# Linear cross-attention, residual and capacity-limited top-2 mixture of experts

A Trainium2 kernel in raw Bass, and a series of changes to it. Each change is traced through the code, then its result is given.

The first phase walks sixteen 512-token chunks through staggered steps: normalise, project queries, keys and values, form a masked state per batch, add the attention output to `x`, and compute router logits. The tensor engine ranks tokens per expert and the vector engine computes their places. The residual rows are stored to `out` by the sync queue and scattered to `slots` by the GPSIMD queue. The second phase loads each expert's 1280 slots, turns them in five groups of 256, runs two split-precision products around a ReLU, scales by the gate and adds the rows into `out` by indirect DMA. Explicit semaphores order the engines, `after(engine, sem, number)` waits for a count of `number + 1`, and many buffers are rings of two to eight places.

## The inputs

The reference program's inputs, by name, type and shape:

~~~text
x: float32 [128, 64, 128]
ctx_1024: float32 [128, 64, 128]
L0_xattn_Wq: float32 [128, 128]
L0_xattn_bq: float32 [128]
L0_xattn_Wk: float32 [128, 128]
L0_xattn_bk: float32 [128]
L0_xattn_Wv: float32 [128, 128]
L0_xattn_bv: float32 [128]
L0_ffn_W_router: float32 [8, 128]
L0_ffn_b_router: float32 [8]
L0_ffn_experts_inter: float32 [8, 128, 512]
L0_ffn_experts_out: float32 [8, 512, 128]
~~~

## The kernel

This version passes the check below. Parts that the changes do not touch are left out, as marked.

~~~python
import concourse.bass as bass
from concourse import mybir
from contextlib import ExitStack
F32 = mybir.dt.float32
F32R = mybir.dt.float32r
BF16 = mybir.dt.bfloat16
I32 = mybir.dt.int32
U32 = mybir.dt.uint32
ALU = mybir.AluOpType
ACT = mybir.ActivationFunctionType
AX = mybir.AxisListType
P = 128
BATCHES, SEQ, D = 128, 64, 128
HEADS, HD = 16, 8
EXPERTS, INNER, TOP_K = 8, 512, 2
TOKENS = BATCHES * SEQ
CAPACITY = -(-TOKENS * 5 // (EXPERTS * 4))
TILES = TOKENS // P
G = 4
CHUNKS = TILES // G
TOK = G * P
SLOTS = EXPERTS * CAPACITY
SLOT_TILES = CAPACITY // P
ROW_GATE, ROW_TOKEN, ROW = D, D + EXPERTS, D + EXPERTS + 8
PARTS = ROW // 16
NO_SLOT = 16384
LN_EPS, L2_EPS = 1e-5, 1e-12
RING = 6
ROWS_RING = 8
PLACES_RING = 4
IT = INNER // P
UNITS = [(0, 1), (1, 1)] + [(c, 2) for c in range(2, CHUNKS, 2)]
LAST = len(UNITS) - 1
DUO = 2 * G
UNASKED = SLOT_TILES * EXPERTS // TOP_K * 9 // 8
POOL_SUMS = (2, 3)
PAIR = 2
GROUPS = SLOT_TILES // PAIR
ALL_GROUPS = EXPERTS * GROUPS
PG = PAIR * P
STEPS = range(-1, CHUNKS + 3)
def valid(chunk):
    return 0 <= chunk < CHUNKS
def after(engine, sem, number):
    if number >= 0:
        engine.wait_ge(sem, number + 1)
def unit_of(chunk):
    return chunk if chunk < 2 else chunk // 2 + 1
def scatters(u):
    return UNITS[u][1] * G * TOP_K
def unasked(u):
    return min(max(UNASKED - UNITS[u][0] * G, 0) * TOP_K, scatters(u))
def may_be_full(u):
    return unasked(u) < scatters(u)
def first_half(s):
    return next((u for u, (first, number) in enumerate(UNITS) if first + number + 1 == s), None)
def second_half(s):
    return first_half(s - 1)
def tiles(u):
    first, number = UNITS[u]
    return slice(first % 2 * G, first % 2 * G + number * G)
class Local:
    def __init__(self, engine, sem):
        self.engine, self.sem, self.count, self.named = engine, sem, 0, {}
    def add(self, instruction, name=None):
        instruction.then_inc(self.sem, 1)
        self.count += 1
        self.named[name] = self.count
    def wait(self, name=None):
        self.engine.wait_ge(self.sem, self.named[name] if name else self.count)
def build(nc, x, ctx_t, wq_t, bq, wkv_t, bkv, wr_t, br, w_in, w_out, out, slots):
    with ExitStack() as stack:
        def sb(name, shape, dt=F32):
            return stack.enter_context(nc.sbuf_tensor(name, shape, dt))
        def sem(name):
            return stack.enter_context(nc.semaphore(name))
# ... lines 77 to 153 left out
        ps0, ps1, ps2, ps3 = [stack.enter_context(nc.psum_tensor(f"ps{i}", [P, 1024], F32)) for i in range(4)]
# ... lines 155 to 162 left out
        HALF = IT * PG // 2
        def output_at(i):
            return 0 if i == 1 else i - 2 if i > 2 else -1
        def turned(t):
            e, g = t // GROUPS, t % GROUPS
            u = e * (GROUPS + 1) + g + (g >= 2)
            return ps2[:, 512 * (u % 2):512 * (u % 2) + PG]
        def centred(e):
            return (ps0, ps1, ps2)[min(e, 2)][:, 0:INNER]
# ... lines 172 to 211 left out
        def norms_of(s):
            return slice(0 if valid(s + 1) else 1, 2 if valid(s - 2) else 1)
        block = stack.enter_context(nc.Block())
        @block.sync
        def _(sp):
            def load(u):
                first, number = UNITS[u]
                last, b = first + number - 1, first % RING
                if last >= RING:
                    after(sp, x1_made, last - RING)
                    after(sp, kv_projected, last - RING)
                if u > 0:
                    sp.dma_start(x_sb[:, b:b + number], x_q[first // 2][:, first % 2:first % 2 + number]) \
                        .then_inc(x_loaded[u], 16)
                sp.dma_start(ct_sb[:, b:b + number, :], ctx_t[:, first * TOK:(first + number) * TOK]
                             .rearrange("d (k t) -> d k t", k=number)).then_inc(ct_loaded[u], 16)
            def store(u):
                if u is None:
                    return
                first, number = UNITS[u]
                b = first % ROWS_RING
                after(sp, place_ready, u)
                sp.dma_start(out_q[first // 2][:, first % 2:first % 2 + number], rows[:, b:b + number]) \
                    .then_inc(x1_stored[u], 16)
            def load_weights(e):
                par = e % 2
                sp.dma_start(wi_sb[:, par, :], w_in[e]).then_inc(weights_loaded[par], 16)
                sp.dma_start(wo_sb[:, par, :].rearrange("p (t h) -> p t h", t=IT),
                             w_out[e].rearrange("p (t h) -> p t h", t=IT)).then_inc(weights_loaded[par], 16)
            def load_slots(e):
                par = e % 2
                sp.dma_start(xg[:, par, 0:PAIR, :], slots_e[e][:, 0:PAIR, :]).then_inc(xg_begun[par], 16)
                sp.dma_start(xg[:, par, PAIR:SLOT_TILES, :], slots_e[e][:, PAIR:SLOT_TILES, :]) \
                    .then_inc(xg_loaded[par], 16)
# ... lines 246 to 266 left out
            for e in range(2, EXPERTS):
# ... lines 268 to 270 left out
                after(sp, gates_made, e - 2)
                sp.wait_ge(rows_added[e % 2], 16 * SLOT_TILES * (e // 2))
                load_slots(e)
        @block.gpsimd
        def _(pool):
# ... lines 276 to 290 left out
            def sum_squares(s):
                squares = sq[:, :, :, :].rearrange("p g a (h i) -> p (g a h) i", i=HD)
                sums_of = ss[:, :, :, :].rearrange("p g a h -> p (g a h)")
                after(pool, kv_squared, s)
                order.add(pool.tensor_tensor(fours[:, :, :], squares[:, :, 0:4], squares[:, :, 4:8], ALU.add))
                order.wait()
                order.add(pool.tensor_tensor(twos[:, :, :], fours[:, :, 0:2], fours[:, :, 2:4], ALU.add))
                order.wait()
                after(pool, kv_rooted, s - 1)
                order.add(pool.tensor_tensor(sums_of, twos[:, :, 0], twos[:, :, 1], ALU.add))
                order.wait()
                pool.tensor_scalar(sums_of, sums_of, L2_EPS * L2_EPS, None, ALU.max).then_inc(norms_ready, 1)
            pool.memset(ones[:, :], 1.0).then_inc(ones_made, 1)
            order.add(pool.memset(bkv_rows[:, :], 0.0))
            order.add(pool.memset(ident[:, :], 0.0))
# ... lines 306 to 358 left out
            def scatter(u, begin, end):
                first, number = UNITS[u]
                for j in range(begin, end):
                    c = first + j // (G * TOP_K)
                    if j % 2 == 0:
                        keep_pace(u, j // 2)
                    pool.indirect_dma_start(
                        slots[:, :], bass.IndirectOffsetOnAxis(ap=place_no[:, u % PLACES_RING, j:j + 1], axis=0),
                        rows[:, c % ROWS_RING, j // TOP_K % G, :], None, bounds_check=SLOTS - 1, oob_is_err=False,
                    ).then_inc(rows_sent[u], 16)
            for u in range(LAST + 1):
# ... lines 370 to 372 left out
                if u < LAST and may_be_full(u):
                    least = pool.value_load(fewest[0:1, u:u + 1])
                    with pool.If(least < CAPACITY):
                        scatter(u, unasked(u), scatters(u))
                        pool.wait_ge(rows_sent[u], 16 * scatters(u))
                if u == LAST:
                    for w in range(LAST):
                        if unasked(w):
                            pool.wait_ge(rows_sent[w], 16 * unasked(w))
                    pool.wait_ge(last_counted, 1)
                    least = pool.value_load(fewest[0:1, u:u + 1])
                    with pool.If(least < CAPACITY):
                        after(pool, place_ready, u)
# ... lines 386 to 388 left out
                    with pool.Else():
                        pool.sem_inc(slots_ready, 1)
            for u in range(LAST + 1):
                pool.wait_ge(x1_stored[u], 16)
            pool.wait_ge(dummies_stored, 16)
            for e in range(EXPERTS):
                after(pool, gates_made, e)
                if e > 0:
                    pool.wait_ge(rows_added[(e - 1) % 2], 16 * SLOT_TILES * ((e - 1) // 2 + 1))
                for j in range(SLOT_TILES):
                    if j % PAIR == 0:
                        after(pool, y_made, e * GROUPS + j // PAIR)
                    pool.indirect_dma_start(
                        out_parts, bass.IndirectOffsetOnAxis(ap=token[:, e, j:j + 1], axis=0),
                        y_sb[:, e % 2, j, :], None, compute_op=ALU.add,
                    ).then_inc(rows_added[e % 2], 16)
            pool.drain()
            for b in range(2):
                pool.wait_ge(rows_added[b], 16 * SLOT_TILES * (EXPERTS // 2))
        @block.scalar
        def _(act):
            act.dma_start(x_sb[:, 0], x_q[0][:, 0]).then_inc(x_loaded[0], 16)
            act.dma_start(wq_sb[:, :], wq_t).then_inc(small_loaded, 16)
            act.dma_start(bq_sb[:, :], bq.rearrange("(p a) -> p a", a=1)).then_inc(small_loaded, 16)
            act.dma_start(wr_sb[:, :], wr_t).then_inc(small_loaded, 16)
            act.wait_ge(consts_made, 2)
            act.activation(unused[:, :], eps_sb[:, :], ACT.Sqrt)
            def roots(s):
                if valid(s + 1) or valid(s - 2):
                    after(act, var_ready, s + 1)
                    after(act, scales_ready, s)
                    act.activation(std[:, norms_of(s), :], mean_var[:, s % 2, norms_of(s), :, 1], ACT.Sqrt,
                                   bias=eps_sb[:, :]).then_inc(std_ready, 1)
            def norm1(n):
                after(act, scales_ready, n)
                after(act, x_turned, n - 2)
                for g in range(G):
                    ins = act.activation(xn[:, n % 2, g, :], x_sb[:, n % RING, g, :], ACT.Identity,
                                         scale=inv[:, (n - 1) % ROWS_RING, 0, g:g + 1], bias=shift[:, (n - 1) % 2, g:g + 1])
                ins.then_inc(x_normed, 1)
            def high_part(e, which):
                par = e % 2
                if which == 0:
                    after(act, wi_centred, e)
                    act.copy(wi_hi[:, par, :], centred(e)).then_inc(weights_high, 1)
                else:
                    act.wait_ge(weights_loaded[par], 32 * (e // 2 + 1))
                    act.copy(wo_hi[:, par, :], wo_sb[:, par, :]).then_inc(weights_high, 1)
            for s in STEPS:
# ... lines 438 to 441 left out
                if s == 0:
                    after(act, x_turned, s)
                    act.copy(xnt[:, :], ps_t).then_inc(xnt_made, 1)
                if valid(s):
                    after(act, kv_projected, s)
                    after(act, norms_ready, s - 1)
                    act.activation(sq[:, :, :, :], ps_kv, ACT.Square).then_inc(kv_squared, 1)
                if valid(s) and s > 0:
                    after(act, x_turned, s)
                    after(act, q_projected, s - 1)
                    act.copy(xnt[:, :], ps_t).then_inc(xnt_made, 1)
                if valid(s):
                    after(act, state_summed, s - 2)
                    act.copy(kvb[:, s % 2], ps_kv).then_inc(kv_copied, 1)
                    if u is None:
                        roots(s)
                if u is not None:
                    after(act, shift_ready, u)
                    act.activation(expo[:, tiles(u), :], shifted[:, tiles(u), :], ACT.Exp).then_inc(exp_ready, 1)
                    if s < CHUNKS + 2:
                        act.activation(unused[:, :], eps_sb[:, :], ACT.Sqrt)
                    if valid(s):
                        roots(s)
                if valid(l):
                    after(act, x1_turned, l)
                    after(act, logits_ready, l - 1)
                    act.copy(x1t[:, :], ps_t).then_inc(x1t_made, 1)
                if not valid(s):
                    roots(s)
                if valid(s):
                    after(act, norms_ready, s)
                    act.activation(kv_norm[:, :, :, :], ss[:, :, :, :], ACT.Sqrt).then_inc(kv_rooted, 1)
                    if s == 0:
                        norm1(n)
                    after(act, q_projected, s)
                    after(act, attended, s - 2)
                    act.activation(qt[:, s % 2, :], ps_q, ACT.Identity, bias=bq_sb[:, :]).then_inc(qt_made, 1)
                if valid(n) and s != 0:
                    norm1(n)
                if s in (CHUNKS, CHUNKS + 2):
                    for which in range(2):
                        high_part((s - CHUNKS) // 2, which)
            after(act, group_turned, 0)
            act.copy(xgt_hi[:, 0, :], turned(0)).then_inc(xgt_high, 1)
            act.wait_ge(up_half, 1)
            act.activation(hid_hi[:, 0, 0:HALF], ps0[:, 0:HALF], ACT.Relu).then_inc(high_half, 1)
            after(act, up_done, 0)
            act.activation(hid_hi[:, 0, HALF:], ps0[:, HALF:], ACT.Relu).then_inc(hid_high, 1)
            after(act, group_turned, 1)
            act.copy(xgt_hi[:, 1, :], turned(1)).then_inc(xgt_high, 1)
            for i in range(1, ALL_GROUPS + 2):
                t, y = i + 1, output_at(i)
                if 0 <= y:
                    after(act, down_done, y)
                    after(act, y_turned, y - 2)
                    act.copy(yt[:, y % 2, :], ps3[:, 512 * (y % 2):512 * (y % 2) + PG]).then_inc(yt_made, 1)
                if t < ALL_GROUPS:
                    after(act, group_turned, t)
                    after(act, up_done, t - 2)
                    act.copy(xgt_hi[:, t % 2, :], turned(t)).then_inc(xgt_high, 1)
                if 0 <= y:
                    e = y // GROUPS
                    if y % GROUPS == 0:
                        after(act, gates_made, e)
                        if e >= 2:
                            act.wait_ge(rows_added[e % 2], 16 * SLOT_TILES * (e // 2))
                    after(act, y_turned, y)
                    for q in range(PAIR):
                        j = y % GROUPS * PAIR + q
                        ins = act.activation(y_sb[:, e % 2, j, :],
                                             ps3[:, 512 * (y % 2) + PG + P * q:512 * (y % 2) + PG + P * (q + 1)],
                                             ACT.Copy, scale=gate[:, e % 2, j:j + 1])
                    ins.then_inc(y_made, 1)
                if i < ALL_GROUPS:
                    after(act, up_done, i)
                    after(act, down_done, i - 2)
                    act.activation(hid_hi[:, i % 2, :], [ps0, ps1][i % 2][:, :], ACT.Relu).then_inc(hid_high, 1)
                if i < ALL_GROUPS and i % GROUPS < 2 and 1 < i // GROUPS + 1 < EXPERTS:
                    high_part(i // GROUPS + 1, i % GROUPS)
        @block.vector
        def _(dve):
            order = Local(dve, dve_order)
            order.add(dve.memset(earlier[:, 0, :], 0.0))
            def spread(scalars, t):
                return scalars.broadcast_to([P, t.stop - t.start, EXPERTS])
            def stats(n):
                dve.wait_ge(x_loaded[unit_of(n)], 16)
                for g in range(G):
                    ins = dve.bn_stats(sums[:, (n - 1) % 2, 0, g, :], x_sb[:, n % RING, g, :])
                order.add(ins, "sums 1")
            def means(s):
                order.wait("sums 1" if valid(s + 1) else "sums 2")
                for ln in range(2)[norms_of(s)]:
                    for g in range(G):
                        ins = dve.bn_aggr(mean_var[:, s % 2, ln, g, :], sums[:, s % 2, ln, g, :])
                ins.then_inc(var_ready, 1)
            def invert(s):
                after(dve, std_ready, s + 1)
                order.add(dve.reciprocal(inv[:, s % ROWS_RING, norms_of(s), :], std[:, norms_of(s), :]), "inverse")
            def shift_means(s):
                order.wait("inverse")
                if valid(s + 1):
                    dve.scalar_tensor_tensor(shift[:, s % 2, :], mean_var[:, s % 2, 0, :, 0], -1.0,
                                             inv[:, s % ROWS_RING, 0, :], ALU.mult, ALU.mult).then_inc(scales_ready, 1)
                else:
                    dve.sem_inc(scales_ready, 1)
            def sum_squares(s):
                after(dve, kv_squared, s)
                order.add(dve.tensor_reduce(ss[:, :, :, :], sq[:, :, :, :].rearrange("p g a (h i) -> p g a h i", i=HD),
                                            AX.X, ALU.add), "squares")
            def guard_norms(s):
                order.wait("squares")
                dve.tensor_scalar(ss[:, :, :, :], ss[:, :, :, :], L2_EPS * L2_EPS, None, ALU.max).then_inc(norms_ready, 1)
            def mask_state(a):
                after(dve, state_summed, a)
                after(dve, attended, a - 1)
                dve.tensor_tensor(state[:, :, :, :].rearrange("p h g d -> p (h g) d"),
                                  ps_state.rearrange("p h g d -> p (h g) d"),
                                  head_mask[:, None, :].broadcast_to([P, 2 * G, D]),
                                  ALU.mult).then_inc(state_made, 1)
            def norm_products(s):
                after(dve, kv_rooted, s)
                order.add(dve.tensor_tensor(key_scale[:, :, :], kv_norm[:, :, 0, :], kv_norm[:, :, 1, :], ALU.mult), "norms")
            def invert_norms(s):
                order.wait("norms")
                order.add(dve.reciprocal(key_scale[:, :, :], key_scale[:, :, :]), "key scale")
            def scale_keys(s):
                after(dve, kv_copied, s)
                order.wait("key scale")
                keys = kvb[:, s % 2, :, 0, :].rearrange("p g (h i) -> p g h i", i=HD)
                dve.tensor_tensor(keys, keys, key_scale[:, :, :, None].broadcast_to([P, G, HEADS, HD]),
                                  ALU.mult).then_inc(kn_made, 1)
            def residual(a):
                after(dve, attended, a)
                if a >= ROWS_RING:
                    w = unit_of(a - ROWS_RING)
                    dve.wait_ge(x1_stored[w], 16)
                    dve.wait_ge(rows_sent[w], 16 * scatters(w))
                dve.tensor_tensor(rows[:, a % ROWS_RING, :, 0:D], x_sb[:, a % RING], ps_o, ALU.add).then_inc(x1_made, 1)
            def stats2(a):
                after(dve, x1_made, a)
                for g in range(G):
                    ins = dve.bn_stats(sums[:, a % 2, 1, g, :], rows[:, a % ROWS_RING, g, 0:D])
                order.add(ins, "sums 2")
            def inverse2(u):
                first, number = UNITS[u]
                k = (first + 2) % ROWS_RING
                return inv[:, k:k + number, 1, :]
            def by_chunk(tile):
                return tile.rearrange("p (k g) e -> p k g e", g=G)
            def scale_logits(u, part):
                first, number = UNITS[u]
                if u == LAST:
                    first, number = first + part - 1, 1
                t = slice(first % 2 * G, first % 2 * G + number * G)
                k = (first + 2) % ROWS_RING
                after(dve, logits_ready, first + number - 1)
                order.add(dve.tensor_tensor(by_chunk(scaled[:, t, :]), by_chunk(ps_logit[:, t, :]),
                                            inv[:, k:k + number, 1, :, None].broadcast_to([P, number, G, EXPERTS]),
                                            ALU.mult), "scaled")
            def experts_of(t, signal):
                order.wait("scaled")
                order.add(dve.tensor_tensor(logit[:, t, :], scaled[:, t, :], spread(br_sb[:, None, :], t), ALU.add), "logits")
                order.wait("logits")
                for g in range(t.start, t.stop):
                    ins = dve.max(best[:, g, :], logit[:, g, :])
                order.add(ins, "best")
                order.wait("best")
                ins = dve.tensor_tensor(shifted[:, t, :], logit[:, t, :], spread(best[:, t, 0:1], t), ALU.subtract)
                if signal is not None:
                    ins.then_inc(signal, 1)
                for g in range(t.start, t.stop):
                    ins = dve.max_index(best_no[:, g, :], best[:, g, :], logit[:, g, :])
                order.add(ins, "best numbers")
            def choices_of(t):
                number = t.stop - t.start
                order.wait("best numbers")
                order.add(dve.tensor_tensor(
                    chosen[:, t, :, :], best_no[:, t, 0:TOP_K, None].broadcast_to([P, number, TOP_K, EXPERTS]),
                    iota8[:, None, None, :].broadcast_to([P, number, TOP_K, EXPERTS]), ALU.is_equal), "chosen")
                order.add(dve.tensor_scalar(first_slot[:, t, :], best_no[:, t, 0:TOP_K], float(CAPACITY), float(NO_SLOT),
                                            ALU.mult, ALU.add), "first slots")
                order.wait("chosen")
                order.add(dve.tensor_tensor(either[:, t, :], chosen[:, t, 0, :], chosen[:, t, 1, :], ALU.add), "either")
            def step(s):
                n, a, l = s + 1, s - 1, s - 2
                p1, p2 = first_half(s), second_half(s)
                if p1 is not None:
                    early, late = (slice(0, G), slice(G, DUO)) if p1 == LAST else (None, tiles(p1))
                if p2 is not None:
                    first, number = UNITS[p2]
                    t, k, columns = tiles(p2), first % ROWS_RING, number * G * TOP_K
                if valid(n):
                    stats(n)
                if p2 is not None:
                    after(dve, exp_ready, p2)
                    order.wait("either")
                    dve.scalar_tensor_tensor(routed[:, t, :], expo[:, t, :], 0.0, either[:, t, :], ALU.is_gt,
                                             ALU.mult).then_inc(routed_ready, 1)
                    order.add(dve.tensor_reduce(total[:, t], expo[:, t, :], AX.X, ALU.add), "total")
                if valid(n) or valid(l):
                    means(s)
                if s == CHUNKS + 1:
                    experts_of(early, None)
                if p2 is not None:
                    after(dve, routed_ready, p2)
                    order.add(dve.tensor_reduce(in_chunk[:, :], routed[:, t, :].rearrange("p g e -> p e g"),
                                                AX.X, ALU.add), "in chunk")
                if valid(s) and s not in POOL_SUMS:
                    sum_squares(s)
                if p2 is not None:
                    order.wait("in chunk")
                    dve.tensor_tensor(earlier[:, 1 - p2 % 2, :], earlier[:, p2 % 2, :], in_chunk[:, :],
                                      ALU.add).then_inc(earlier_ready, 1)
                    order.wait("total")
                    order.add(dve.reciprocal(total[:, t], total[:, t]), "inverse total")
                elif valid(n) or valid(l):
                    invert(s)
                if valid(s) and s not in POOL_SUMS:
                    guard_norms(s)
                if p2 == LAST:
                    low_part(0, 0)
                if p2 is not None:
                    after(dve, rank_ready, p2)
                    order.add(dve.scalar_tensor_tensor(fits[:, t, :], ps_rank[:, t, :], float(CAPACITY), routed[:, t, :],
                                                       ALU.is_lt, ALU.mult), "fits")
                    if may_be_full(p2) and p2 < LAST:
                        dve.tensor_reduce(fewest[0:1, p2:p2 + 1], ps_rank[0:1, t.start + unasked(p2) // TOP_K, :],
                                          AX.X, ALU.min)
                    if valid(n) or valid(l):
                        invert(s)
                    order.wait("fits")
                    dve.scalar_tensor_tensor(place[:, t, :], ps_rank[:, t, :], -float(NO_SLOT), fits[:, t, :], ALU.add,
                                             ALU.mult).then_inc(rank_taken, 1)
                if valid(n) or valid(l):
                    shift_means(s)
                if s == CHUNKS + 1:
                    choices_of(early)
                if p2 is not None:
                    order.wait("inverse total")
                    order.add(dve.tensor_tensor(coef[:, 0:number, :], total[:, t].rearrange("p (k g) -> p k g", g=G),
                                                inverse2(p2), ALU.mult), "coef")
                if valid(a):
                    mask_state(a)
                if p2 is not None:
                    after(dve, rank_taken, p2)
                    order.add(dve.tensor_tensor(
                        place_k[:, t, :, :], chosen[:, t, :, :],
# ... lines 690 to 700 left out
                if p2 is not None:
# ... lines 702 to 704 left out
                    if p2 >= PLACES_RING:
                        dve.wait_ge(rows_sent[p2 - PLACES_RING], 16 * scatters(p2 - PLACES_RING))
                    dve.tensor_tensor(place_no[:, p2 % PLACES_RING, 0:columns],
                                      place_f[:, t, :].rearrange("p g k -> p (g k)"),
# ... lines 709 to 711 left out
                if s == CHUNKS:
                    dve.wait_ge(last_summed, 1)
                    scale_logits(LAST, 1)
                    dve.tensor_reduce(fewest[0:1, LAST:LAST + 1], ps_last[0:1, :], AX.X, ALU.min).then_inc(last_counted, 1)
                if p1 is not None:
                    scale_logits(p1, 2)
# ... lines 718 to 723 left out
                if p1 is not None:
                    choices_of(late)
            def low_part(e, which):
                par = e % 2
                after(dve, weights_high, 2 * e + which)
                if which == 0:
                    dve.tensor_tensor(wi_lo[:, par, :], centred(e), wi_hi[:, par, :].bitcast(F32),
                                      ALU.subtract).then_inc(weights_low, 1)
                else:
                    dve.tensor_tensor(wo_lo[:, par, :], wo_sb[:, par, :], wo_hi[:, par, :].bitcast(F32),
                                      ALU.subtract).then_inc(weights_low, 1)
# ... lines 735 to 742 left out
            def turned_low(t):
                after(dve, xgt_high, t)
                dve.tensor_tensor(xgt_lo[:, t % 2, :], turned(t),
                                  xgt_hi[:, t % 2, :].bitcast(F32), ALU.subtract).then_inc(xgt_low, 1)
            def gates_of(e):
                par = e % 2
                dve.wait_ge(xg_loaded[par], 16 * (e // 2 + 1))
                if e >= 2:
                    after(dve, y_made, (e - 2) * GROUPS + GROUPS - 1)
                dve.tensor_copy(gate[:, par, :], xg[:, par, :, ROW_GATE + e])
                if e == 0:
                    order.wait("filled")
                dve.copy_predicated(token[:, e, :], filled[:, e, :],
                                    xg[:, par, :, ROW_TOKEN].bitcast(I32)).then_inc(gates_made, 1)
            turned_low(0)
            low_part(0, 1)
            dve.wait_ge(high_half, 1)
            dve.scalar_tensor_tensor(hid_lo[:, 0, 0:HALF], ps0[:, 0:HALF], 0.0, hid_hi[:, 0, 0:HALF].bitcast(F32),
                                     ALU.max, ALU.subtract).then_inc(low_half, 1)
            after(dve, hid_high, 0)
            dve.scalar_tensor_tensor(hid_lo[:, 0, HALF:], ps0[:, HALF:], 0.0, hid_hi[:, 0, HALF:].bitcast(F32),
                                     ALU.max, ALU.subtract).then_inc(hid_low, 1)
            dve.wait_ge(all_summed, 1)
            order.add(dve.tensor_tensor(filled[:, :, :], slot_no[:, None, :].broadcast_to([P, EXPERTS, SLOT_TILES]),
                                        ps_count[:, :, None].broadcast_to([P, EXPERTS, SLOT_TILES]), ALU.is_lt), "filled")
            turned_low(1)
            low_part(1, 0)
            gates_of(0)
            low_part(1, 1)
            for i in range(1, ALL_GROUPS):
                t = i + 1
                if t < ALL_GROUPS:
                    turned_low(t)
                    if t % GROUPS == 1:
                        gates_of(t // GROUPS)
                after(dve, hid_high, i)
                after(dve, down_done, i - 2)
                dve.scalar_tensor_tensor(hid_lo[:, i % 2, :], [ps0, ps1][i % 2][:, :], 0.0,
                                         hid_hi[:, i % 2, :].bitcast(F32), ALU.max,
                                         ALU.subtract).then_inc(hid_low, 1)
                if i % GROUPS < 2 and 1 < i // GROUPS + 1 < EXPERTS:
                    low_part(i // GROUPS + 1, i % GROUPS)
        @block.tensor
        def _(pe):
            def idle_products(number):
                for _ in range(number):
                    pe.matmul(ps_q[:, 0:P], ones[:, :], ones[:, :], start=True, stop=True)
            pe.wait_ge(ones_made, 1)
            idle_products(52)
            pe.wait_ge(consts_made, 2)
            def centre_wi(e):
                pe.wait_ge(weights_loaded[e % 2], 32 * (e // 2 + 1))
                pe.matmul(centred(e), centre[:, :], wi_sb[:, e % 2, :], start=True, stop=True).then_inc(wi_centred, 1)
            def turn_input(n):
                after(pe, x_normed, n)
                for g in range(G):
                    ins = pe.transpose(ps_t[:, P * g:P * (g + 1)], xn[:, n % 2, g, :], ident[:, :])
                ins.then_inc(x_turned, 1)
            for s in STEPS:
                n, a, l = s + 1, s - 1, s - 2
# ... lines 803 to 824 left out
                if s == 0:
                    pe.wait_ge(small_loaded, 16 * 4)
                    pe.matmul(ps_logit[:, 0, :], centre[:, :], wr_sb[:, :], start=True, stop=True).then_inc(wr_turned, 1)
                if valid(s):
                    after(pe, xnt_made, s)
                    after(pe, qt_made, s - 1)
                    pe.matmul(ps_q, wq_sb[:, :], xnt[:, :], start=True, stop=True).then_inc(q_projected, 1)
                if valid(n):
                    if s == -1:
# ... lines 834 to 851 left out
                if u is not None:
                    after(pe, routed_ready, u)
                    t = tiles(u)
                    pe.matmul(ps_rank[:, t, :], before[:, :], routed[:, t, :], start=True, stop=False)
                    for g in range(1, t.stop - t.start):
                        pe.matmul(ps_rank[:, t.start + g:t.stop, :], ones[:, :], routed[:, t.start:t.stop - g, :],
                                  start=False, stop=False)
                    pe.matmul(ps_rank[:, t, :], ones[:, :],
                              earlier[:, u % 2, None, :].broadcast_to([P, t.stop - t.start, EXPERTS]),
                              start=False, stop=True).then_inc(rank_ready, 1)
                if s == CHUNKS:
                    after(pe, kv_copied, CHUNKS - 1)
                    centre_wi(0)
                if valid(l):
                    if l == 0:
                        pe.wait_ge(wr_ready, 1)
                    after(pe, x1t_made, l)
                    if u is not None:
                        after(pe, rank_taken, u)
                    if s == CHUNKS + 1:
                        pe.wait_ge(last_counted, 1)
                    for g in range(G):
                        ins = pe.matmul(ps_logit[:, l % 2 * G + g, :], x1t[:, P * g:P * (g + 1)], wr_mid[:, :],
                                        start=True, stop=True)
                    ins.then_inc(logits_ready, 1)
                if s == CHUNKS:
                    after(pe, earlier_ready, u)
                    pe.matmul(ps_last, ones[:, :], earlier[:, 1 - u % 2, :], start=True, stop=True).then_inc(last_summed, 1)
                if s == CHUNKS + 1:
                    after(pe, state_made, CHUNKS - 1)
                    centre_wi(1)
                    idle_products(10)
                if valid(a):
                    after(pe, qt_made, a)
                    after(pe, state_made, a)
                    after(pe, x1_made, a - 1)
                    for g in range(G):
                        for h in range(2):
                            tokens = slice(P * g + SEQ * h, P * g + SEQ * (h + 1))
                            ins = pe.matmul(ps_o[SEQ * h:SEQ * (h + 1), g, :], qt[:, a % 2, tokens], state[:, h, g, :],
                                            start=True, stop=True)
                    ins.then_inc(attended, 1)
                if s == CHUNKS:
                    idle_products(16)
                if valid(n) and n > 0:
                    if valid(l):
                        after(pe, x1t_made, l)
                    else:
                        after(pe, xnt_made, s)
                    turn_input(n)
            idle_products(5)
            def turn_back(y):
                after(pe, yt_made, y)
                after(pe, y_made, y - 2)
                for q in range(PAIR):
                    ins = pe.transpose(ps3[:, 512 * (y % 2) + PG + P * q:512 * (y % 2) + PG + P * (q + 1)],
                                       yt[:, y % 2, P * q:P * (q + 1)], ident[:, :])
                ins.then_inc(y_turned, 1)
            def turn(t):
                e, g = t // GROUPS, t % GROUPS
                if g < 2:
                    pe.wait_ge((xg_begun, xg_loaded)[g][e % 2], 16 * (e // 2 + 1))
                if g == 3 and e + 1 < EXPERTS:
                    after(pe, weights_low, 2 * (e + 1))
                else:
                    after(pe, xgt_low, t - 1 if g == 2 else t - 2)
                for q in range(PAIR):
                    ins = pe.transpose(turned(t)[:, P * q:P * (q + 1)],
                                       xg[:, e % 2, g * PAIR + q, 0:D], ident[:, :])
                ins.then_inc(group_turned, 1)
            def up(i, k):
                par = i // GROUPS % 2
                bank = [ps0, ps1][i % 2][:, PG * k:PG * (k + 1)]
                w_hi, w_lo = (w[:, par, P * k:P * (k + 1)] for w in (wi_hi, wi_lo))
                pe.matmul(bank, w_hi, xgt_hi[:, i % 2, :], start=True, stop=False)
                pe.matmul(bank, w_hi, xgt_lo[:, i % 2, :], start=False, stop=False)
                return pe.matmul(bank, w_lo, xgt_hi[:, i % 2, :], start=False, stop=True)
            def down(m, k):
                par = m // GROUPS % 2
                bank = ps3[:, 512 * (m % 2):512 * (m % 2) + PG]
                h_hi, h_lo = (h[:, m % 2, PG * k:PG * (k + 1)] for h in (hid_hi, hid_lo))
                w_hi, w_lo = (w[:, par, D * k:D * (k + 1)] for w in (wo_hi, wo_lo))
                pe.matmul(bank, w_hi, h_hi, start=(k == 0), stop=False)
                pe.matmul(bank, w_hi, h_lo, start=False, stop=False)
                return pe.matmul(bank, w_lo, h_hi, start=False, stop=(k == IT - 1))
            turn(0)
            idle_products(20)
            after(pe, weights_low, 0)
            after(pe, xgt_low, 0)
            for k in range(IT):
                ins = up(0, k)
                if k == IT // 2 - 1:
                    ins.then_inc(up_half, 1)
            ins.then_inc(up_done, 1)
            after(pe, rank_taken, LAST)
            after(pe, earlier_ready, LAST)
            pe.matmul(ps_count, ones[:, :], earlier[:, 1 - LAST % 2, :], start=True, stop=True).then_inc(all_summed, 1)
            turn(1)
            after(pe, weights_low, 1)
            for k in range(IT):
                if k == 0:
                    pe.wait_ge(low_half, 1)
                if k == IT // 2:
                    after(pe, hid_low, 0)
                ins = down(0, k)
            ins.then_inc(down_done, 1)
            for i in range(1, ALL_GROUPS + 2):
                t, m, y = i + 1, i - 1, output_at(i)
                if t < ALL_GROUPS:
                    turn(t)
                if i < ALL_GROUPS:
                    e = i // GROUPS
                    if i % GROUPS == 0:
                        after(pe, weights_low, 2 * e)
                    if i == 1:
# ... lines 967 to 969 left out
                    for k in range(IT):
                        ins = up(i, k)
                        if k == 1 and 0 <= y:
                            turn_back(y)
                    ins.then_inc(up_done, 1)
# ... lines 975 to 986 left out
def kernel(x, ctx_1024, L0_xattn_Wq, L0_xattn_bq, L0_xattn_Wk, L0_xattn_bk, L0_xattn_Wv, L0_xattn_bv,
# ... lines 988 to 1005 left out
    drams = [nc.dram_tensor(name + "_dram", a.shape, F32, kind="ExternalInput").ap() for name, a in arrays.items()]
    out = nc.dram_tensor("out_dram", (TOKENS + P, ROW), F32, kind="ExternalOutput").ap()
    slots = nc.dram_tensor("slots_dram", (SLOTS, ROW), F32).ap()
# ... lines 1009 to 1013 left out
~~~

## The check

Each version is built for the chip and then run in the instruction-level simulator with its race detector on. The run must end, and the outputs must be finite and agree with the reference within bounds. A version can fail by a data race (a PSUM bank conflict among them), a semaphore race, a deadlock, NaN or inf, wrong values, a read of memory that it has not written, or a refusal by the build. The simulator fills memory that was never written with NaN and refuses most reads of bytes that still belong to an earlier tile.

## Change 1, to the kernel above

~~~diff
--- before.py
+++ after.py
@@ -398,10 +398,16 @@
                 for j in range(SLOT_TILES):
                     if j % PAIR == 0:
                         after(pool, y_made, e * GROUPS + j // PAIR)
-                    pool.indirect_dma_start(
-                        out_parts, bass.IndirectOffsetOnAxis(ap=token[:, e, j:j + 1], axis=0),
-                        y_sb[:, e % 2, j, :], None, compute_op=ALU.add,
-                    ).then_inc(rows_added[e % 2], 16)
+                    if e == 0:
+                        pool.indirect_dma_start(
+                            out_parts, bass.IndirectOffsetOnAxis(ap=token[:, e, j:j + 1], axis=0),
+                            y_sb[:, e % 2, j, :], None,
+                        ).then_inc(rows_added[e % 2], 16)
+                    else:
+                        pool.indirect_dma_start(
+                            out_parts, bass.IndirectOffsetOnAxis(ap=token[:, e, j:j + 1], axis=0),
+                            y_sb[:, e % 2, j, :], None, compute_op=ALU.add,
+                        ).then_inc(rows_added[e % 2], 16)
             pool.drain()
             for b in range(2):
                 pool.wait_ge(rows_added[b], 16 * SLOT_TILES * (EXPERTS // 2))
@@ -499,7 +505,7 @@
                     after(act, group_turned, t)
                     after(act, up_done, t - 2)
                     act.copy(xgt_hi[:, t % 2, :], turned(t)).then_inc(xgt_high, 1)
-                if 0 <= y:
+                if GROUPS <= y:
                     e = y // GROUPS
                     if y % GROUPS == 0:
                         after(act, gates_made, e)
@@ -769,8 +775,20 @@
             low_part(1, 0)
             gates_of(0)
             low_part(1, 1)
-            for i in range(1, ALL_GROUPS):
-                t = i + 1
+            def first_outputs(y):
+                after(dve, y_turned, y)
+                for q in range(PAIR):
+                    j = y * PAIR + q
+                    ins = dve.scalar_tensor_tensor(y_sb[:, 0, j, :],
+                                                   ps3[:, 512 * (y % 2) + PG + P * q:512 * (y % 2) + PG + P * (q + 1)],
+                                                   gate[:, 0, j:j + 1], xg[:, 0, j, 0:D], ALU.mult, ALU.add)
+                ins.then_inc(y_made, 1)
+            for i in range(1, ALL_GROUPS + 2):
+                t, y = i + 1, output_at(i)
+                if 0 <= y < GROUPS:
+                    first_outputs(y)
+                if i >= ALL_GROUPS:
+                    continue
                 if t < ALL_GROUPS:
                     turned_low(t)
                     if t % GROUPS == 1:
~~~

The change has the vector engine compute expert 0's outputs in `first_outputs`, adding the row from `xg`, and makes expert 0's scatter a plain write. Two things are to be checked: whether every increment of `y_made`, now made by two engines, stands for the group its waiters take it for, and whether the write of `gate[:, 0]` in `gates_of(0)` has completed before `first_outputs` reads it.

`first_outputs` makes groups 0 to 4 at i = 1, 3, 4, 5 and 6, with one `y_made` increment each; under `if GROUPS <= y` the scalar engine starts with group 5 at i = 7. It waits there for `turn_back(5)`, issued behind `up(7, 1)`, which reads what `turned_low(7)` writes, and `turned_low(7)` stands behind `first_outputs(4)`. The counts keep group order.

In `gates_of(0)` the `tensor_copy` into `gate[:, par, :]` carries no increment; `gates_made` rises on the `copy_predicated` after it. `first_outputs(0)` reads `gate[:, 0, j:j + 1]` with `after(dve, y_turned, y)` as its own single wait. That count comes from `turn_back(0)`, behind `yt_made` and `down_done` of group 0, and `down(0, k)` needs `low_half` and `hid_low`, both raised before `gates_of(0)`.

No semaphore therefore orders the write of `gate` before its read, which is a data race. The Trainium skill (VectorE: DVE Perf Modes) measures a stale scalar between consecutive instructions and finds it gone with one instruction between them; two intervene here, so by that measurement a chip would read the new `gate`.

Verdict: it fails with a data race.

Result: the version failed with a data race.

~~~text
RaceCondition: Single-core race (core 0)
READ(gate) without proper synchronization with prior op WRITE(gate) which is DVE instruction #718, but this READ is only synchronized with DVE instructions through #717.
Prior Instruction I-3087 : DVE TensorCopy wait:S[xg_loaded0]>=16 out=[dt.float32@gate_set:[[20, 128], [1, 10]]] in=[dt.float32@xg_set+128:[[2880, 128], [144, 10]]] 
Current Instruction I-3093 : DVE TensorScalarPtr wait:S[y_turned]>=1 out=[dt.float32@y_sb_set:[[2560, 128], [1, 128]]] in=[dt.float32@ps3_set+256:[[1024, 128], [1, 128]], dt.float32@gate_set:[[20, 128], [1, 1]], dt.float32@xg_set:[[2880, 128], [1, 128]]] op0=AluOpType.mult reverse0=False op1=AluOpType.add reverse1=False apply_transpose=False is_tensor_scalar_addr=False is_scalar_tensor_tensor=True is_tensor_tensor_scan=False negate_second_output=False 
~~~

## Change 2, to the kernel above

~~~diff
--- before.py
+++ after.py
@@ -874,9 +874,6 @@
                         ins = pe.matmul(ps_logit[:, l % 2 * G + g, :], x1t[:, P * g:P * (g + 1)], wr_mid[:, :],
                                         start=True, stop=True)
                     ins.then_inc(logits_ready, 1)
-                if s == CHUNKS:
-                    after(pe, earlier_ready, u)
-                    pe.matmul(ps_last, ones[:, :], earlier[:, 1 - u % 2, :], start=True, stop=True).then_inc(last_summed, 1)
                 if s == CHUNKS + 1:
                     after(pe, state_made, CHUNKS - 1)
                     centre_wi(1)
@@ -892,14 +889,23 @@
                                             start=True, stop=True)
                     ins.then_inc(attended, 1)
                 if s == CHUNKS:
-                    idle_products(16)
-                if valid(n) and n > 0:
+                    after(pe, rank_taken, u)
+                    after(pe, earlier_ready, u)
+                    pe.matmul(ps_last, ones[:, :], earlier[:, 1 - u % 2, :], start=True, stop=True).then_inc(last_summed, 1)
+                if valid(n):
+                    after(pe, x_normed, n)
                     if valid(l):
                         after(pe, x1t_made, l)
-                    else:
+                    elif valid(s):
                         after(pe, xnt_made, s)
-                    turn_input(n)
+                    for g in range(G):
+                        ins = pe.transpose(ps_t[:, P * g:P * (g + 1)], xn[:, n % 2, g, :], ident[:, :])
+                    ins.then_inc(x_turned, 1)
             idle_products(5)
+            after(pe, rank_taken, LAST)
+            after(pe, earlier_ready, LAST)
+            pe.matmul(ps_count, ones[:, :], earlier[:, 1 - LAST % 2, :], start=True, stop=True).then_inc(all_summed, 1)
+            idle_products(36)
             def turn_back(y):
                 after(pe, yt_made, y)
                 after(pe, y_made, y - 2)
@@ -935,7 +941,6 @@
                 pe.matmul(bank, w_hi, h_lo, start=False, stop=False)
                 return pe.matmul(bank, w_lo, h_hi, start=False, stop=(k == IT - 1))
             turn(0)
-            idle_products(20)
             after(pe, weights_low, 0)
             after(pe, xgt_low, 0)
             for k in range(IT):
@@ -943,9 +948,6 @@
                 if k == IT // 2 - 1:
                     ins.then_inc(up_half, 1)
             ins.then_inc(up_done, 1)
-            after(pe, rank_taken, LAST)
-            after(pe, earlier_ready, LAST)
-            pe.matmul(ps_count, ones[:, :], earlier[:, 1 - LAST % 2, :], start=True, stop=True).then_inc(all_summed, 1)
             turn(1)
             after(pe, weights_low, 1)
             for k in range(IT):
~~~

The change moves the `ps_last` and `ps_count` products and the idle products, and turns the input inline under `valid(n)` in place of `valid(n) and n > 0`. Two things are to be checked: whether `x_turned` rises exactly once for each chunk, chunk 0 included, and whether `ps_count` keeps its sums from its new place until the vector engine's `filled` instruction has read them.

The starting kernel's printed call, `turn_input(n)` under `valid(n) and n > 0`, serves chunks 1 to 15. `turn_input(1)` waits for `xnt_made` of chunk 0, which the scalar engine raises only after `x_turned` reaches 1. Chunk 0's turn therefore has a place of its own, which the diff leaves alone. With `if valid(n):` step -1 turns chunk 0 again: it waits for `x_normed`, and since `l` and `s` are both invalid it waits for neither `x1t_made` nor `xnt_made`.

`x_turned` thus rises twice for chunk 0. The first rise releases `act.copy(xnt[:, :], ps_t)` while the other four transposes write the same `ps_t`. The older set cannot wait for that copy, which depends on it, and the new set does not. A tensor-engine write and a scalar-engine read meet in one bank and its quadrants, a collision by the Trainium skill (PSUM — Partial Sum Buffer).

`ps_count` is one product with `start=True, stop=True`; later starts clear bits, not data. It comes after the whole `STEPS` loop, so the collision is met first.

Verdict: it fails with a data race.

Result: the version failed with a data race.

~~~text
PsumBankConflict: PSUM bank conflict (core 0): Activation READ(ps2) and the earlier PE WRITE(ps2) both use PSUM bank 4, partitions 0-31, and nothing orders them: the earlier instruction is PE instruction #68 and engine Activation is only synchronized with PE instructions through #60. Two engines may not access one 2048-byte PSUM bank within the same 32-partition quadrant at the same time, reads included and whether or not their bytes overlap (here partitions 0-127 on PE and 0-127 on Activation): the bank is one single-ported RAM per partition and the hardware does not arbitrate. On trn2 the NEFF runs to completion and NRT reports TRAINIUM_NC_ERROR_TYPE_PSUM_COLLISION (NRT_EXEC_COMPLETED_WITH_ERR, code 1004), a colliding read can return corrupted data and a colliding Activation or DVE write is mostly dropped; measured for every pairing of a PE write, an Activation read or write and a DVE read or write in one block, clean across quadrants and across banks. Order the two with a semaphore wait, or put them on different banks. (neuron-cc's scheduler fences such pairs, in a pass concourse does not run; Tile serializes the accesses to each PSUM bank.)
[cut]
~~~

## Change 3, to the kernel above

~~~diff
--- before.py
+++ after.py
@@ -451,10 +451,10 @@
                     after(act, q_projected, s - 1)
                     act.copy(xnt[:, :], ps_t).then_inc(xnt_made, 1)
                 if valid(s):
+                    if u is None:
+                        roots(s)
                     after(act, state_summed, s - 2)
                     act.copy(kvb[:, s % 2], ps_kv).then_inc(kv_copied, 1)
-                    if u is None:
-                        roots(s)
                 if u is not None:
                     after(act, shift_ready, u)
                     act.activation(expo[:, tiles(u), :], shifted[:, tiles(u), :], ACT.Exp).then_inc(exp_ready, 1)
@@ -471,12 +471,10 @@
                 if valid(s):
                     after(act, norms_ready, s)
                     act.activation(kv_norm[:, :, :, :], ss[:, :, :, :], ACT.Sqrt).then_inc(kv_rooted, 1)
-                    if s == 0:
-                        norm1(n)
                     after(act, q_projected, s)
                     after(act, attended, s - 2)
                     act.activation(qt[:, s % 2, :], ps_q, ACT.Identity, bias=bq_sb[:, :]).then_inc(qt_made, 1)
-                if valid(n) and s != 0:
+                if valid(n):
                     norm1(n)
                 if s in (CHUNKS, CHUNKS + 2):
                     for which in range(2):
~~~

The change puts `roots(s)` ahead of the `kvb` copy where `u is None`, and issues `norm1(n)` at step 0 after the `qt` activation, as at other steps. Two things are to be checked: whether the vector engine can reach the `var_ready` increment of step `s` without `kv_copied` of chunk `s`, and whether the tensor engine can reach `q_projected` of chunk 0 without `x_normed` of chunk 1.

`roots(s)` waits for `var_ready` at s + 2 and `scales_ready` at s + 1. `means` raises `var_ready` once a step from s = -1, so the first is step s's own count; the second belongs to step s - 1. With no `p2`, only `stats(n)` precedes `means(s)` in `step(s)`, and it waits for `x_loaded`. The vector engine meets `kv_copied` of chunk s in `scale_keys(s)`, whose `key_scale` needs `kv_rooted` of chunk s, raised behind `roots(s)` in either order. `var_ready` is thus reached before the `kvb` copy, and the copy keeps its wait on `state_summed`.

At step 0 `norm1(1)` now stands behind `after(act, q_projected, s)`. That product waits for `xnt_made` of chunk 0, copied earlier in the scalar queue; `qt_made` of -1 is no wait. `x_normed` of chunk 1 is awaited in `turn_input(1)`, at the end of the tensor engine's step 0, behind the product. `norm1(1)` itself needs `shift_means(0)`, fed by `roots(0)`, issued before it. No circle closes, and each reader keeps its semaphore.

Verdict: it passes the check.

Result: the version passed the check.
